# A change to a kernel

A Trainium2 kernel in raw Bass. Each change is traced through the code before it is run; then its result is given, and at the end why.

## The inputs

From the reference program:

~~~python
kernel_name = 'mk_decoder_preln_d2_seqx_r8_c6e62e'
~~~

The reference program's inputs, by name, type and shape:

~~~text
x: float32 [32, 128, 128]
ctx_1024: float32 [32, 128, 128]
L0_attn_w_q: float32 [128, 128]
L0_attn_w_k: float32 [128, 128]
L0_attn_w_v: float32 [128, 128]
L0_attn_w_o: float32 [128, 128]
L0_attn_rel_bias_table: float32 [32, 16]
L0_xattn_Wq: float32 [1024, 128]
L0_xattn_bq: float32 [1024]
L0_xattn_Wk: float32 [1024, 128]
L0_xattn_bk: float32 [1024]
L0_xattn_Wv: float32 [1024, 128]
L0_xattn_bv: float32 [1024]
L0_xattn_Wo: float32 [128, 1024]
L0_xattn_bo: float32 [128]
L0_ffn_Wg: float32 [128, 8]
L0_ffn_bg: float32 [8]
L0_ffn_W1: float32 [8, 128, 512]
L0_ffn_b1: float32 [8, 512]
L0_ffn_W2: float32 [8, 512, 128]
L0_ffn_b2: float32 [8, 128]
L0_ffn_gamma: float32 [128]
L0_ffn_beta: float32 [128]
L1_attn_w_q: float32 [1024, 128]
L1_attn_w_kv: float32 [128, 128]
L1_attn_w_out: float32 [128, 1024]
L1_attn_ln_g: float32 [128]
L1_attn_ln_b: float32 [128]
L1_attn_lno_g: float32 [128]
L1_attn_lno_b: float32 [128]
L1_xattn_Wq: float32 [128, 128]
L1_xattn_bq: float32 [128]
L1_xattn_Wk: float32 [128, 128]
L1_xattn_bk: float32 [128]
L1_xattn_Wv: float32 [128, 128]
L1_xattn_bv: float32 [128]
L1_xattn_Wo: float32 [128, 128]
L1_xattn_bo: float32 [128]
L1_ffn_expert_sel: float32 [64, 128]
L1_ffn_keys: float32 [64, 128, 128]
L1_ffn_values: float32 [64, 128, 128]
~~~

## The kernel

This version passes the check below. Parts that the changes do not touch are left out, as marked.

~~~python
from collections import namedtuple
from contextlib import ExitStack, contextmanager
import numpy as np
import concourse.bass as bass
from concourse import mybir
F32 = mybir.dt.float32
F16 = mybir.dt.float16
BF16 = mybir.dt.bfloat16
U32 = mybir.dt.uint32
I32 = mybir.dt.int32
ALU = mybir.AluOpType
ACT = mybir.ActivationFunctionType
AX_X = mybir.AxisListType.X
P = 128
NSEQ = 32
H = 16
DH = P // H
HG = 4
NG = H // HG
# ... lines 20 to 27 left out
    def __init__(self, nc, phase_name, name, slots, per_turn=1, credit=1):
        self.sem = [nc.alloc_semaphore(f"{phase_name}_{name}_{s}") for s in range(slots)]
        self.per_turn, self.credit = per_turn, credit
    def at(self, turn, item=0):
# ... lines 32 to 34 left out
    before = nc.snapshot_sems()
# ... lines 36 to 42 left out
def stages(nc, phase_name, slots, names, grouped=(), paired=()):
    made = {n: Stage(nc, phase_name, n, slots) for n in names}
    made.update({n: Stage(nc, phase_name, n, slots, 2) for n in paired})
    made.update({n: Stage(nc, phase_name, n, slots, NG, 2) for n in grouped})
    return named("Stages", made)
def open_stages(eng, *opened):
    for stage in opened:
        for s in stage.sem:
            eng.sem_inc(s, stage.credit)
class Steps:
    def __init__(self, eng, sem, turn=0, per_turn=0):
        self.eng, self.sem, self.turn, self.per_turn, self.n, self.base = eng, sem, turn, per_turn, 0, 0
    def mark(self, ins):
        ins.then_inc(self.sem, 1)
        self.n += 1
        return self.n
    def after(self, n=None):
# ... lines 60 to 65 stand in the diff
    def close(self):
        assert self.n == self.per_turn, self.n
def timetable(tasks, period, latency, slots):
    step, turn = 0.05, period * slots
    cells = round(period / step)
    busy, end, rows = {}, {}, {}
    for engine, stage, length, follows in tasks:
# ... lines 73 to 85 left out
        assert at * step <= turn, (stage, at * step, turn)
        name, group = stage if isinstance(stage, tuple) else (stage, None)
        for s in range(slots):
            at = first * step + s * period
            rows.setdefault(engine, []).append((at % turn, s, name, at >= turn, group))
    return {e: [(name, s, late, group) for _, s, name, late, group in sorted(r, key=lambda x: x[0])]
            for e, r in rows.items()}
def score_tasks(stage, length, engine, taken_by, taken_length, first, second):
    tasks = []
    for g in range(NG):
        follows = first if g == 0 else second if g == 1 else [(engine, (taken_by, g - 2))]
# ... lines 97 to 111 stand in the diff
        steps.leave(turns - 1)
    for name, s, late, group in order:
        if late:
            call(name, s, turns - 1, group)
def norm_stats(dve, steps, gate, x, stat, mom, done):
    steps.mark(dve.bn_stats(stat, x))
    steps.after()
    dve.sem_inc(gate, 1)
    steps.mark(dve.bn_aggr(mom, stat))
    steps.after()
    dve.tensor_scalar(mom[:, 1:2], mom[:, 1:2], EPS, None, ALU.add).then_inc(done, 1)
def hankel(scratch, part):
    base = scratch[part, :, 0:P]
    return bass.AP(tensor=base.tensor, offset=base.offset, ap=[[1, P], [NREL, H], [1, P]])
def layer0_attention(nc, a, xres, scratch, xs):
    SL = 4
    TURNS = NSEQ // SL
# ... lines 129 to 131 left out
    with phase(nc) as ctx:
        def sb(name, shape, dt=F32):
            return ctx.enter_context(nc.sbuf_tensor(name, shape, dt))
        def sem(name):
            return nc.alloc_semaphore(name)
# ... lines 137 to 158 left out
        xn, xt = sb("xn", [P, SL, P]), sb("xt", [P, SL, P])
# ... lines 160 to 191 left out
        order = timetable(
# ... lines 193 to 268 left out
        def _(pool):
# ... lines 270 to 288 left out
            def power(s, i, n):
# ... lines 290 to 294 left out
        def _(dve):
            open_stages(dve, t.var, t.xn, t.low, t.biased, t.nmx, t.colmax, t.ao, t.vo, t.x1)
            dve.wait_ge(w_in, 16 * 22)
            dve.tensor_scalar(wq[:, :], wq[:, :], DH ** -0.5, None, ALU.mult).then_inc(consts, 1)
# ... lines 299 to 309 left out
            dve.tensor_scalar(wqk[:, :], bank[1][0][:, 0:P], sc, None, ALU.mult).then_inc(fold_ready, 1)
            dve.tensor_scalar(ucol[:, :], bank[1][0][:, P:P + 1], sc, None, ALU.mult).then_inc(fold_ready, 1)
            dve.tensor_scalar(wr[:, :], ones[:, :], bank[1][0][:, P + 1:P + 2], sc, ALU.mult,
                              ALU.mult).then_inc(fold_ready, 1)
            dve.tensor_scalar(rows[:, 0:P], ones[0:1, :], bank[1][1][0:1, P:P + 1], sc, ALU.mult,
                              ALU.mult).then_inc(fold_ready, 1)
# ... lines 316 to 318 left out
            for part, copies in COPIES.items():
                for copy in copies:
                    dve.tensor_copy(pick[part][:, :, :, copy, :],
                                    ident[:, :].rearrange("p (g j d) -> p j g d", g=NG, j=HG)).then_inc(picks, 1)
            dve.wait_ge(x_in, 64)
            dve.wait_ge(table_ready, NG)
            steps = Steps(dve, vsteps)
            def norm(s, i, n):
# ... lines 327 to 334 left out
                dve.tensor_scalar(mom[:, s, 1:2], mom[:, s, 1:2], EPS, None,
                                  ALU.add).then_inc(t.var.sem[s], 1)
            def centre(s, i, n):
                dve.wait_ge(t.rstd.sem[s], i * 2 + (n + 2))
                dve.sem_inc(vgate, 1)
                dve.tensor_scalar(xn[:, s, :], xres[:, i * SL + s, :], mom[:, s, 0:1], rstd[:, s:s + 1],
                                  ALU.subtract, ALU.mult).then_inc(t.xn.sem[s], 1)
# ... lines 342 to 346 left out
            def biased(s, i, g):
                dve.wait_ge(t.sh_ps.sem[s], t.sh_ps.at(i, g))
                dve.tensor_tensor(eh[:, s, g * 512:(g + 1) * 512], bank[s][g % 2][:, :],
                                  btab[:, g * 512:(g + 1) * 512], ALU.add).then_inc(t.biased.sem[s], 1)
            def row_max(s, i, g):
# ... lines 352 to 355 left out
            def divide(s, i):
# ... lines 357 to 360 left out
                dve.tensor_tensor(ao[:, s, :].rearrange("p (h d) -> p h d", h=H), o[:, :, 0:DH],
                                  rcp[:, s, :].unsqueeze(2).to_broadcast([P, H, DH]),
                                  ALU.mult).then_inc(t.ao.sem[s], 1)
            def add1(s, i):
                dve.wait_ge(t.x1_ps.sem[s], t.x1_ps.at(i))
                dve.sem_inc(vgate, 1)
                dve.tensor_tensor(xres[:, i * SL + s, :], xres[:, i * SL + s, :], bank[s][1][:, 0:P],
                                  ALU.add).then_inc(t.x1.sem[s], 1)
# ... lines 369 to 372 left out
            def scale_v(s, i):
# ... lines 374 to 377 left out
                dve.tensor_scalar(vo[:, s, :], bank[s][1][:, 0:P], einv[:, s:s + 1], None,
                                  ALU.mult).then_inc(t.vo.sem[s], 1)
# ... lines 380 to 387 left out
        def _(act):
# ... lines 389 to 394 left out
            def turned(s, i, n):
                act.wait_ge(t.xt_ps.sem[s], i * 2 + (n + 2))
                act.copy(xt[:, s, :], bank[s][0][:, 0:P]).then_inc(t.xt.sem[s], 1)
# ... lines 398 to 441 left out
        def _(pe):
# ... lines 443 to 473 left out
            pe.wait_ge(table_ready, NG)
            def turn(s, i, n):
                pe.wait_ge(t.xn.sem[s], i * 2 + (n + 2))
                pe.transpose(bank[s][0][:, 0:P], xn[:, s, :], ident[:, :]).then_inc(t.xt_ps.sem[s], 1)
            def project(s, i):
                pe.wait_ge(t.xt.sem[s], i * 2 + 2)
# ... lines 480 to 522 left out
            def weigh(s, i, g):
                if g == 0:
                    pe.wait_ge(t.pt.sem[s], t.pt.at(i, NG - 1))
# ... lines 526 to 551 left out
            def ctx_scores(s, i):
                pe.wait_ge(t.cg.sem[s], t.cg.at(i, 1))
                pe.wait_ge(t.xt.sem[s], i * 2 + 3)
                pe.matmul(bank[s][0][:, 0:P], gk[:, s, :], xt[:, s, :], start=True, stop=False)
# ... lines 556 to 565 left out
                pe.matmul(bank[s][0][:, 0:P], ones3[:, :], row3[:, 2 * P:3 * P], start=False, stop=True
                          ).then_inc(t.x2_ps.sem[s], 1)
            run(pe, order["pe"], TURNS, {
# ... lines 569 to 575 stand in the diff
    TILES = SB * KEPT + E
    RING = 2
    TPT = RING * TG
    TURNS = TILES // TPT
    LEAD = 2
    UNITS, WR = 2 * E, 4
    QUAD, CR = 4, 2
    QUADS = NSEQ // QUAD
# ... lines 584 to 587 left out
    with phase(nc) as ctx:
        def sb(name, shape, dt=F32):
            return ctx.enter_context(nc.sbuf_tensor(f"e0_{name}", shape, dt))
        def sem(name):
            return nc.alloc_semaphore(f"e0_{name}")
        ident, wg, bg = sb("ident", [P, P]), sb("wg", [P, E]), sb("bg", [1, E])
        causal, number = sb("causal", [P, P]), sb("number", [P, 64])
        neghalf, onesf = sb("neghalf", [P, NSEQ]), sb("onesf", [1, P])
# ... lines 596 to 602 stand in the diff
        count, filled, tiles = sb("count", [E, 1]), sb("filled", [E, NSEQ]), sb("tiles", [E, 1])
        tiles_row, slots_row = sb("tiles_row", [E, P], BF16), sb("slots_row", [E, P], BF16)
        last_tile, past = sb("last_tile", [E, 1]), sb("past", [E, TILES], BF16)
        whose = sb("whose", [1, HALVES * TILES], I32)
# ... lines 607 to 616 stand in the diff
        bias3 = sb("bias3", [3, E, STRIDE], BF16)
        xg, yo = sb("xg", [P, RING, TG, P]), sb("yo", [P, RING, TG, P])
        xh, xl = sb("xh", [P, RING, TG * P], F16), sb("xl", [P, RING, TG * P], F16)
        hidden = sb("hidden", [P, 4, HID4])
        hh, hl = sb("hh", [P, 4, HID4], F16), sb("hl", [P, 4, HID4], F16)
        yg = sb("yg", [P, CR, QUAD, KEPT, P])
# ... lines 623 to 627 left out
        vsteps, var_ready, rstd_ready, xn_ready = sem("vsteps"), sem("var"), sem("rstd"), sem("xn")
        turned_ps, xt_ready, logits_ps = sem("turned_ps"), sem("xt"), sem("logits_ps")
# ... lines 630 to 632 left out
        address_ready, above_ready, share_ready = sem("address"), sem("above"), sem("share")
        scattered = [sem(f"scattered{h}") for h in range(HALVES)]
# ... lines 635 to 638 left out
        y_out = [sem(f"y_out{r}") for r in range(RING)]
        gathered = [sem(f"gathered{c}") for c in range(CR)]
        combined, nearly = sem("combined"), sem("nearly")
# ... lines 642 to 658 left out
        def _(sp):
# ... lines 660 to 675 left out
            for r in range(RING):
                sp.sem_inc(y_out[r], 16)
            def load(i, r):
                sp.wait_ge(rows_ps, i * RING + (r + 1))
                sp.dma_start(xg[:, r, :, :], rows_of(xs, i, r)).then_inc(rows_in[r], 16)
            def save(i, r):
                sp.wait_ge(y_ready, i * RING + (r + 1 + RING))
                sp.dma_start(rows_of(ys, i, r), yo[:, r, :, :]).then_inc(y_out[r], 16)
            for h in range(HALVES):
                sp.wait_ge(scattered[h], 16 * SB * KEPT)
# ... lines 686 to 689 left out
                with sp.Fori(h * TURNS, (h + 1) * TURNS - 1) as i:
                    for r in range(RING):
                        load(i + 1, r)
# ... lines 693 to 698 stand in the diff
            pool.memset(ones[:, :], 1.0).then_inc(consts_g, 1)
            pool.memset(onesf[:, :], 1.0).then_inc(consts_g, 1)
            pool.wait_ge(consts_g, 3)
            for h in range(HALVES):
# ... lines 703 to 715 left out
            for h in range(HALVES):
                pool.wait_ge(address_ready, h + 1)
                for q in range(h * SB, (h + 1) * SB):
                    for k in range(KEPT):
                        pool.indirect_dma_start(xs, bass.IndirectOffsetOnAxis(ap=address[:, q, k:k + 1], axis=0),
# ... lines 721 to 735 stand in the diff
        def _(dve):
            steps = Steps(dve, vsteps)
            def stats(h):
                for q in range(h * SB, (h + 1) * SB):
                    m = dve.bn_stats(stat[:, q, :], xres[:, q, :])
# ... lines 741 to 746 left out
                dve.tensor_scalar(mom[:, h * SB:(h + 1) * SB, 1], mom[:, h * SB:(h + 1) * SB, 1], EPS, None,
                                  ALU.add).then_inc(var_ready, 1)
            def centre(h):
                dve.wait_ge(rstd_ready, h + 1)
                for q in range(h * SB, (h + 1) * SB):
                    m = dve.tensor_scalar(xn[:, q, :], xres[:, q, :], mom[:, q, 0:1], rstd[:, q:q + 1],
                                          ALU.subtract, ALU.mult)
# ... lines 754 to 782 left out
            dve.tensor_scalar(edges[:, :], number[:, 0:NSEQ], float(P), None, ALU.mult).then_inc(consts, 1)
            dve.wait_ge(consts, 2)
            dve.tensor_tensor(upto_me[:, :], before_me[:, :], ident[:, :], ALU.add).then_inc(consts, 1)
# ... lines 786 to 809 left out
            def regions(h):
# ... lines 811 to 818 left out
                dve.tensor_scalar(slots_row[:, :], ones[0:E, :], tiles[:, 0:1], float(P), ALU.mult,
                                  ALU.mult).then_inc(tiles_ready, 1)
                dve.tensor_scalar(tiles_row[:, :], ones[0:E, :], tiles[:, 0:1], None, ALU.mult).then_inc(tiles_ready, 1)
# ... lines 822 to 828 left out
                dve.tensor_scalar(whose[:, h * TILES:(h + 1) * TILES], counts[0:1, 64 + h * TILES:64 + (h + 1) * TILES],
                                  float(E - 1), float(STRIDE), ALU.min, ALU.mult).then_inc(whose_ready, 1)
# ... lines 831 to 856 left out
            steps.mark(dve.tensor_reduce(gate[:, :, :], same[:, :, :, :], AX_X, ALU.add))
            steps.after()
            steps.mark(dve.tensor_tensor(gate[:, :, :], gate[:, :, :],
                                         gap[:, :].unsqueeze(2).to_broadcast([P, NSEQ, KEPT]), ALU.mult))
# ... lines 861 to 864 left out
            dve.sem_inc(combined, CR)
# ... lines 866 to 873 left out
            def results(i, t):
                if t % TG == TG - 1:
                    r = t // TG
                    dve.wait_ge(down_ps, i * TPT + (t + 1 + 4))
                    dve.wait_ge(y_out[r], i * 16 + 16)
                    dve.tensor_copy(yo[:, r, :, :].rearrange("p j d -> p (j d)"), bank[6 + r][:, :]).then_inc(y_ready, 1)
            def combine(b):
                dve.wait_ge(gathered[b % CR], 16 * QUAD * KEPT * (b // CR + 1))
# ... lines 882 to 889 stand in the diff
                m.then_inc(combined, 1)
            stream(dve, TURNS, x_low, hidden_low, results)
            for i in range(TURNS, 2 * TURNS):
# ... lines 893 to 900 stand in the diff
            def turned_rows(g):
                act.wait_ge(turned_ps, g + 1)
                if g > 1:
                    act.wait_ge(logits_ps, g - 1)
                act.copy(xt[:, g % 2, :], turned[g % 2][:, :]).then_inc(xt_ready, 1)
# ... lines 906 to 935 left out
        def _(pe):
# ... lines 937 to 1009 left out
            def down(i, t, v):
# ... lines 1011 to 1018 left out
                pe.matmul(out, ones[0:3, :], rows3[:, bass.ds(v + HID4, P)], start=False, stop=True).then_inc(down_ps, 1)
            def experts_of(first, n):
                return nc.values_load_multi_w_load_instructions(
                    whose[0:1, bass.ds(first, n)], engines=[mybir.EngineType.PE], min_val=0,
                    max_val=(E - 1) * STRIDE, skip_runtime_bounds_check_because="the table holds min(expert, 7)")[1]
            def turn(i, last):
# ... lines 1025 to 1029 left out
            pe.wait_ge(whose_ready, HALVES)
# ... lines 1031 to 1034 left out
            v = experts_of(0, LEAD)
            for t in range(LEAD):
                up(0, t, v[t])
# ... lines 1038 to 1050 stand in the diff
        def sem(name):
            return nc.alloc_semaphore(f"s1_{name}")
        wq, wk, wv = sb("wq", [P, HID]), sb("wk", [P, P]), sb("wv", [P, D])
# ... lines 1054 to 1061 left out
        y, xn, xt = sb("y", [P, SL, P]), sb("xn", [P, SL, P]), sb("xt", [P, SL, P])
        qth, qtl = sb("qth", [P, SL, HC, P], F16), sb("qtl", [P, SL, HC, P], F16)
        kth, ktl = sb("kth", [P, SL, P], F16), sb("ktl", [P, SL, P], F16)
        va = sb("va", [P, SL, D])
# ... lines 1066 to 1071 stand in the diff
            sem("w_in"), sem("consts_g"), sem("consts"), sem("vsteps"), sem("vgate"), sem("pgate"), sem("tgate"))
        t = stages(nc, "s1", SL, (
            "var", "rstd", "xn", "xt_ps", "xt", "qa_ps", "qb_ps", "qh", "ql", "kv_ps", "kv", "kl",
# ... lines 1075 to 1080 stand in the diff
        order = timetable(
            [("pool", ("shift", 0), 0.4, [])] +
            normed(0, [], "gain_and_add", 0.85) + normed(1, [("dve", ("gain_and_add", 0))], "centre", 0.4) +
            [("pool", ("shift", 1), 0.4, [("dve", ("centre", 1))])] +
            normed(2, [("dve", ("centre", 1))], "centre", 0.4) +
            [("pe", "turn", 0.3, [("dve", ("centre", 2))]),
             ("act", "turned", 0.45, [("pe", "turn")]),
# ... lines 1088 to 1092 left out
             ("dve", "keys_low", 0.35, [("act", "keys_values")])] +
            [task for pair in range(2) for task in (
                ("pe", ("scores", pair), 2.2, [("dve", "keys_low")] if pair == 0 else [("act", ("exps", 1))]),
                ("dve", ("row_max", 2 * pair), 0.7, [("pe", ("scores", pair))]),
                ("dve", ("row_max", 2 * pair + 1), 0.7, [("pe", ("scores", pair))]),
                ("act", ("exps", 2 * pair), 1.45, [("dve", ("row_max", 2 * pair))]),
                ("act", ("exps", 2 * pair + 1), 1.45, [("dve", ("row_max", 2 * pair + 1))]))] +
            [task for g in range(NG) for task in (
                ("dve", ("total", g), 0.9, [("act", ("exps", g))]),
                ("pool", ("scale", g), 1.2, [("dve", ("total", g))]))] +
            [task for g in range(NG) for task in (
                ("pe", ("turn_weights", g), 0.6,
                 [("pool", ("scale", g)), ("act", ("exps", g + 2) if g < 2 else ("weights", g - 2))]),
# ... lines 1106 to 1123 left out
        def _(pool):
# ... lines 1125 to 1128 left out
            def power(s, i, n):
# ... lines 1130 to 1132 left out
            def shift(s, i, n):
# ... lines 1134 to 1136 left out
                x = xres[:, i * SL + s, :]
                pool.tensor_tensor(x, x, rows[:, 2 * n + 1, :], ALU.add).then_inc(t.shifted.sem[s], 1)
            def scale(s, i, g):
                pool.wait_ge(t.rcp.sem[s], t.rcp.at(i, g))
# ... lines 1141 to 1147 stand in the diff
            dve.wait_ge(w_in, 16 * (NLOADS + 1))
            dve.wait_ge(consts_g, 1)
            dve.tensor_copy(identb[:, :], ident[:, :]).then_inc(consts, 1)
# ... lines 1151 to 1156 stand in the diff
                if n == 1:
                    dve.wait_ge(t.ffn_added.sem[s], t.ffn_added.at(i))
                if n == 2:
# ... lines 1160 to 1164 left out
            def centre(s, i, n):
                dve.wait_ge(t.rstd.sem[s], i * NORMS + (n + 2))
                dve.sem_inc(vgate, 1)
                done = t.x_normed if n == 1 else t.xn
                dve.tensor_scalar(xn[:, s, :], normed_rows(s, i, n), mom[:, s, 0:1], rstd[:, s:s + 1],
                                  ALU.subtract, ALU.mult).then_inc(done.sem[s], 1)
            def gain_and_add(s, i, n):
                x, which = xres[:, i * SL + s, :], n // 3
                dve.wait_ge(t.rstd.sem[s], i * NORMS + (n + 2))
                dve.sem_inc(vgate, 1)
                steps.mark(dve.scalar_tensor_tensor(y[:, s, :], normed_rows(s, i, n), mom[:, s, 0:1],
                                                    rows[:, 2 * which, :], ALU.subtract, ALU.mult))
                steps.after()
                dve.wait_ge(t.shifted.sem[s], t.shifted.at(i, which))
                added = dve.scalar_tensor_tensor(x, y[:, s, :], rstd[:, s:s + 1], x, ALU.mult, ALU.add)
# ... lines 1180 to 1188 left out
            def keys_low(s, i):
                dve.wait_ge(t.kv.sem[s], t.kv.at(i))
                dve.tensor_tensor(ktl[:, s, :], bank[s][1][:, 0:P], kth[:, s, :], ALU.subtract).then_inc(t.kl.sem[s], 1)
            def row_max(s, i, g):
# ... lines 1193 to 1196 left out
            def total_and_reciprocal(s, i, g):
                dve.wait_ge(t.e.sem[s], t.e.at(i, g))
                heads = slice(g * HG, (g + 1) * HG)
                steps.mark(dve.tensor_reduce(total[:, s, heads],
                                             ex[:, s, g * HG * P:(g + 1) * HG * P].rearrange("p (h k) -> p h k", h=HG),
                                             AX_X, ALU.add))
                steps.after()
# ... lines 1204 to 1210 stand in the diff
            act.wait_ge(w_in, 16 * (NLOADS + 1))
            def turned(s, i):
                act.wait_ge(t.xt_ps.sem[s], t.xt_ps.at(i))
                act.activation(xt[:, s, :], bank[s][0][:, 0:P], ACT.Identity, bias=bin_[:, 0:1],
                               scale=gin[:, 0:1]).then_inc(t.xt.sem[s], 1)
# ... lines 1216 to 1242 left out
        def _(pe):
# ... lines 1244 to 1248 left out
            def turn(s, i):
                pe.wait_ge(t.xn.sem[s], t.xn.at(i))
                pe.transpose(bank[s][0][:, 0:P], xn[:, s, :], ident[:, :]).then_inc(t.xt_ps.sem[s], 1)
            def queries(s, i):
                pe.wait_ge(t.xt.sem[s], t.xt.at(i))
# ... lines 1254 to 1308 left out
def layer1_cross_attention(nc, a, xres):
    SL = 4
    TURNS = NSEQ // SL
# ... lines 1312 to 1316 left out
    with phase(nc) as ctx:
        def sb(name, shape, dt=F32):
            return ctx.enter_context(nc.sbuf_tensor(f"c1_{name}", shape, dt))
        def sem(name):
            return nc.alloc_semaphore(f"c1_{name}")
# ... lines 1322 to 1330 left out
        xn, xt = sb("xn", [P, SL, P]), sb("xt", [P, SL, P])
# ... lines 1332 to 1352 left out
        order = timetable(
# ... lines 1354 to 1405 left out
        def _(pool):
# ... lines 1407 to 1412 left out
            def power(s, i):
# ... lines 1414 to 1416 left out
            def keep(s, i, g):
                pool.wait_ge(t.over.sem[s], t.over.at(i, g))
                pool.wait_ge(t.e.sem[s], t.e.at(i, g))
                pool.tensor_tensor(sc[:, s, g * 512:(g + 1) * 512].rearrange("p (h k) -> p h k", h=HG), over[:, s, :, :],
                                   ex[:, s, :].rearrange("p (h k) -> p h k", h=HG), ALU.mult).then_inc(t.kept.sem[s], 1)
            run(pool, order["pool"], TURNS, {"power": power, "keep": keep})
        @block.vector
        def _(dve):
# ... lines 1425 to 1429 left out
            dve.tensor_scalar(bq[:, :], bq[:, :], DH ** -0.5, None, ALU.mult).then_inc(parts_ready, 1)
            dve.wait_ge(parts_ready, 1)
            dve.wait_ge(picks, len(COPIES))
            for part, copies in COPIES.items():
                for copy in copies:
                    dve.tensor_copy(pick[part][:, :, :, copy, :],
                                    ident[:, :].rearrange("p (g j d) -> p j g d", g=NG, j=HG)).then_inc(picks, 1)
# ... lines 1437 to 1446 left out
            def norm(s, i):
                dve.sem_inc(vgate, 1)
                norm_stats(dve, steps, vgate, xres[:, i * SL + s, :], stat[:, s, :], mom[:, s, :], t.var.sem[s])
            def centre(s, i):
                dve.wait_ge(t.rstd.sem[s], t.rstd.at(i))
                dve.sem_inc(vgate, 1)
                dve.tensor_scalar(xn[:, s, :], xres[:, i * SL + s, :], mom[:, s, 0:1], rstd[:, s:s + 1],
                                  ALU.subtract, ALU.mult).then_inc(t.xn.sem[s], 1)
# ... lines 1455 to 1484 left out
            def divide(s, i):
# ... lines 1486 to 1489 left out
                dve.tensor_tensor(ao[:, s, :].rearrange("p (h d) -> p h d", h=H), o[:, :, 0:DH],
                                  rcp[:, s, :].unsqueeze(2).to_broadcast([P, H, DH]),
                                  ALU.mult).then_inc(t.ao.sem[s], 1)
            def add(s, i):
# ... lines 1494 to 1500 left out
        def _(act):
# ... lines 1502 to 1505 left out
            def turned(s, i):
# ... lines 1507 to 1509 left out
                act.copy(xt[:, s, :], bank[s][0][:, 0:P]).then_inc(t.xt.sem[s], 1)
# ... lines 1511 to 1550 left out
        def _(pe):
# ... lines 1552 to 1559 left out
            def turn(s, i):
                pe.wait_ge(t.xn.sem[s], t.xn.at(i))
                pe.wait_ge(ctx_in.sem[s], i * 16 + 17)
                pe.transpose(bank[s][1][:, 0:P], cx[:, s, :], ident[:, :]).then_inc(t.c_ps.sem[s], 1)
                pe.transpose(bank[s][0][:, 0:P], xn[:, s, :], ident[:, :]).then_inc(t.xt_ps.sem[s], 1)
            def project(s, i):
                pe.wait_ge(t.xt.sem[s], t.xt.at(i))
                pe.wait_ge(t.c.sem[s], t.c.at(i))
                pe.matmul(bank[s][1][:, 0:P], wq[:, :], xt[:, s, :], start=True, stop=True).then_inc(t.q_ps.sem[s], 1)
# ... lines 1569 to 1607 left out
            def weigh(s, i, g):
                if g == 0:
                    pe.wait_ge(t.pt.sem[s], t.pt.at(i, NG - 1))
# ... lines 1611 to 1633 left out
def layer1_experts(nc, a, xres, xs, ys, out):
    E, KEPT, TG, SB = 64, 4, 4, 8
    BANKS = NSEQ // SB
    HALVES = 2
    HSEQ, HBANKS = NSEQ // HALVES, BANKS // HALVES
    TILES = HSEQ * KEPT + E
    RING = 4
    TURNS = TILES // TG // RING
    XR, DR = 4, 2
    UNITS, WR = 2 * E // 4, 4
    QUAD, CR = 4, 2
    with phase(nc) as ctx:
        def sb(name, shape, dt=F32):
            return ctx.enter_context(nc.sbuf_tensor(f"e1_{name}", shape, dt))
        def sem(name):
            return nc.alloc_semaphore(f"e1_{name}")
# ... lines 1650 to 1654 left out
        xn, xt = sb("xn", [P, NSEQ, P]), sb("xt", [P, 2, TG * P])
# ... lines 1656 to 1665 left out
        address = sb("address", [P, NSEQ, KEPT], I32)
        same, gate = sb("same", [P, 2, KEPT, E]), sb("gate", [P, NSEQ, KEPT])
# ... lines 1668 to 1671 left out
        yg = sb("yg", [P, CR, QUAD, KEPT, P])
# ... lines 1673 to 1677 left out
        vsteps, var_ready, rstd_ready, xn_ready = sem("vsteps"), sem("var"), sem("rstd"), sem("xn")
        turned_ps, xt_ready, logits_ps, sel_ready = sem("turned_ps"), sem("xt"), sem("logits_ps"), sem("sel")
# ... lines 1680 to 1682 left out
        address_ready, gsteps = sem("address"), sem("gsteps")
        scattered = [sem(f"scattered{h}") for h in range(HALVES)]
# ... lines 1685 to 1688 left out
        y_out = [sem(f"y_out{r}") for r in range(RING)]
        gathered = [sem(f"gathered{c}") for c in range(CR)]
        combined, stored = sem("combined"), sem("stored")
# ... lines 1692 to 1712 left out
        def _(sp):
# ... lines 1714 to 1721 left out
            for r in range(RING):
                sp.sem_inc(y_out[r], 16)
            def load(i, r):
                sp.wait_ge(rows_ps, i * RING + (r + 1))
                sp.dma_start(xg[:, r, :, :], rows_of(xs, i, r)).then_inc(rows_in[r], 16)
            for h in range(HALVES):
                sp.wait_ge(scattered[h], 16 * HSEQ * KEPT)
# ... lines 1729 to 1733 left out
            for b in range(NSEQ // QUAD):
                sp.wait_ge(combined, CR + b + 1)
                sp.dma_start(out[QUAD * b:QUAD * b + QUAD].rearrange("s t c -> t s c"),
                             xres[:, QUAD * b:QUAD * b + QUAD, :]).then_inc(stored, 16)
            sp.wait_ge(stored, 16 * (NSEQ // QUAD))
        @block.gpsimd
        def _(pool):
# ... lines 1741 to 1743 left out
            def power(b):
# ... lines 1745 to 1749 left out
            for b in range(BANKS):
                pool.wait_ge(address_ready, b + 1)
                for q in range(b * SB, (b + 1) * SB):
                    for k in range(KEPT):
                        pool.indirect_dma_start(xs, bass.IndirectOffsetOnAxis(ap=address[:, q, k:k + 1], axis=0),
                                                xn[:, q, :], None).then_inc(scattered[b // HBANKS], 16)
            for b in range(NSEQ // QUAD):
                if b % (HSEQ // QUAD) == 0:
                    for r in range(RING):
                        pool.wait_ge(y_out[r], 16 * ((b // (HSEQ // QUAD) + 1) * TURNS + 1))
                pool.wait_ge(combined, b + 1)
                for q in range(QUAD):
                    for k in range(KEPT):
                        pool.indirect_dma_start(yg[:, b % CR, q, k, :], None, ys[0:(b // (HSEQ // QUAD) + 1) * TILES * P, :],
                                                bass.IndirectOffsetOnAxis(ap=address[:, b * QUAD + q, k:k + 1], axis=0)
                                                ).then_inc(gathered[b % CR], 16)
        @block.vector
        def _(dve):
            steps = Steps(dve, vsteps)
            def stats(b):
# ... lines 1770 to 1777 left out
                dve.tensor_scalar(mom[:, b * SB:(b + 1) * SB, 1], mom[:, b * SB:(b + 1) * SB, 1], EPS, None,
                                  ALU.add).then_inc(var_ready, 1)
# ... lines 1780 to 1811 left out
            dve.tensor_scalar(edges[:, :], number[:, 0:NSEQ], float(P), None, ALU.mult).then_inc(consts, 1)
            for k in range(TILES // E):
                dve.tensor_scalar(tile_no[:, k * E:(k + 1) * E], number[0:E, :], float(k * E), None,
                                  ALU.add).then_inc(consts, 1)
            dve.memset(earlier[:, :, 0, :], 0.0).then_inc(earlier_ready, 1)
            dve.wait_ge(consts, 2 + TILES // E)
            dve.tensor_tensor(upto_me[:, :], before_me[:, :], ident[:, :], ALU.add).then_inc(consts, 1)
# ... lines 1819 to 1848 left out
            def regions(h):
# ... lines 1850 to 1857 left out
                dve.tensor_scalar(slots_row[:, :], ones[0:E, :], tiles[:, 0:1], float(P), ALU.mult,
                                  ALU.mult).then_inc(tiles_ready, 1)
                dve.tensor_scalar(tiles_row[:, :], ones[0:E, :], tiles[:, 0:1], None, ALU.mult).then_inc(tiles_ready, 1)
# ... lines 1861 to 1868 left out
                dve.tensor_scalar(whose[:, h * TILES:(h + 1) * TILES], counts[0:1, 64 + h * TILES:64 + (h + 1) * TILES],
                                  float(E - 1), float(4 * P), ALU.min, ALU.mult).then_inc(whose_ready, 1)
# ... lines 1871 to 1888 left out
            def gates(i):
# ... lines 1890 to 1895 left out
                dve.tensor_tensor(same[:, :, :, :], same[:, :, :, :],
                                  sel[:, two, :].unsqueeze(2).to_broadcast([P, 2, KEPT, E]), ALU.mult).then_inc(gsteps, 1)
                dve.wait_ge(gsteps, i * 3 + 3)
                dve.tensor_reduce(gate[:, two, :], same[:, :, :, :], AX_X, ALU.add).then_inc(gsteps, 1)
# ... lines 1900 to 1912 left out
            def y_even(i, r):
                if r % 2 == 0:
                    dve.wait_ge(down_ps, i * RING + (r + 1 + XR))
                    dve.wait_ge(y_out[r], i * 16 + 16)
                    dve.tensor_copy(yo[:, r, :, :].rearrange("p j d -> p (j d)"), bank[4 + r % DR][:, :]
                                    ).then_inc(y_ready[0], 1)
            def combine(b):
                dve.wait_ge(gathered[b % CR], 16 * QUAD * KEPT * (b // CR + 1))
                for k in range(KEPT):
                    for q in range(QUAD):
                        n = b * QUAD + q
                        m = dve.scalar_tensor_tensor(xres[:, n, :], yg[:, b % CR, q, k, :], gate[:, n, k:k + 1],
                                                     xres[:, n, :], ALU.mult, ALU.add)
                    if k < KEPT - 1:
                        steps.mark(m)
                        steps.after()
                m.then_inc(combined, 1)
            dve.sem_inc(combined, CR)
# ... lines 1931 to 1950 left out
        def _(act):
            act.wait_ge(w_in, 64)
            def turned_rows(g):
# ... lines 1954 to 1956 left out
                act.copy(xt[:, g % 2, :], turned[g % 2][:, :]).then_inc(xt_ready, 1)
# ... lines 1958 to 1981 left out
            def y_odd(i, r):
                if r % 2:
                    act.wait_ge(down_ps, i * RING + (r + 1 + XR))
                    act.wait_ge(y_out[r], i * 16 + 16)
                    act.copy(yo[:, r, :, :].rearrange("p j d -> p (j d)"), bank[4 + r % DR][:, :]
                             ).then_inc(y_ready[1], 1)
                    for n in (r - 1, r):
                        act.wait_ge(y_ready[n % 2], i * (RING // 2) + (n // 2 + 1 + 2))
                        act.dma_start(rows_of(ys, i, n), yo[:, n, :, :]).then_inc(y_out[n], 16)
# ... lines 1991 to 1993 left out
        def _(pe):
# ... lines 1995 to 2038 left out
            for h in range(HALVES):
# ... lines 2040 to 2044 left out
                if h == 0:
                    pe.wait_ge(consts, 2 + TILES // E + 1)
# ... lines 2047 to 2077 left out
            def experts_of(i, r):
                return nc.values_load_multi_w_load_instructions(
                    whose[0:1, bass.ds((i * RING + r) * TG, TG)], engines=[mybir.EngineType.PE], min_val=0,
                    max_val=(E - 1) * 4 * P, skip_runtime_bounds_check_because="the table holds min(expert, 63)")[1]
            def turn(i, last):
# ... lines 2083 to 2095 left out
            for h in range(HALVES):
# ... lines 2097 to 2099 left out
                with pe.Fori(0, TURNS - 1) as i:
                    turn(i + h * TURNS, False)
                turn((h + 1) * TURNS - 1, True)
def decoder(nc, a, scratch, out):
    xs = nc.dram_tensor("slots_in", (256 * P, P), F32, kind="Internal").ap()
    ys = nc.dram_tensor("slots_out", (256 * P, P), F32, kind="Internal").ap()
# ... lines 2106 to 2113 stand in the diff
    n = -np.arange(-(P - 1), P)
    size = np.abs(n)
    large = 8 + (np.log(np.maximum(size, 1).astype(np.float32) / np.float32(8)) / np.float32(np.log(16.0))
# ... lines 2117 to 2130 left out
def tiled_heads(w):
    t = np.asarray(w).T.reshape(-1, NG, HG, 1, DH).transpose(0, 2, 1, 3, 4)
    return np.ascontiguousarray(np.broadcast_to(t, (len(t), HG, NG, REP, DH))).reshape(len(t), 4 * P)
# ... lines 2134 to 2173 left out
~~~

## The check

Each version is built for the chip and then run in the instruction-level simulator with its race detector on. The run must end, and the outputs must be finite and agree with the reference within bounds. A version can fail by a data race, a semaphore race, a deadlock, NaN or inf, wrong values, a read of memory that it has not written, or a refusal by the build. The simulator fills memory that was never written with NaN and refuses most reads of bytes that still belong to an earlier tile.

## Change 1, to the kernel above

~~~diff
--- before.py
+++ after.py
@@ -60,6 +60,8 @@
         self.eng.wait_ge(self.sem, self.turn * self.per_turn + (self.base + (n or self.n)))
     def enter(self, turn, per_turn):
         self.base, self.n, self.turn, self.per_turn = self.n, 0, turn, per_turn
+    def again(self, turn):
+        self.n, self.turn = 0, turn
     def leave(self, turns):
         assert self.n == self.per_turn, self.n
         self.base, self.n, self.turn, self.per_turn = self.base + turns * self.per_turn, 0, 0, 0
@@ -97,15 +99,23 @@
         tasks.append(("pe", (stage, g), length, follows))
         tasks.append((engine, (taken_by, g), taken_length, [("pe", (stage, g))]))
     return tasks
-def run(eng, order, turns, stages, steps=None, per_turn=0):
+def run(eng, order, turns, stages, steps=None, per_turn=0, written=0, beside=None):
     def call(name, s, i, group):
         stages[name](s, i) if group is None else stages[name](s, i, group)
     for name, s, late, group in order:
         if not late:
             call(name, s, 0, group)
-    with eng.Fori(1, turns) as i:
+    if steps:
+        steps.enter(0, per_turn)
+    for i in range(1, 1 + written):
         if steps:
-            steps.enter(i - 1, per_turn)
+            steps.again(i - 1)
+        for name, s, late, group in order:
+            call(name, s, i - 1 if late else i, group)
+            beside(name, s, i, group)
+    with eng.Fori(1 + written, turns) as i:
+        if steps:
+            steps.again(i - 1)
         for name, s, late, group in order:
             call(name, s, i - 1 if late else i, group)
     if steps:
@@ -569,7 +579,7 @@
                 "turn": turn, "project": project, "spread": spread, "value": value, "scores": scores, "turn_weights": turn_weights,
                 "weigh": weigh, "turn_heads": turn_heads, "turn_out": turn_out, "project_out": project_out,
                 "turn_ctx": turn_ctx, "ctx_keys": ctx_keys, "ctx_scores": ctx_scores, "ctx_weigh": ctx_weigh})
-def layer0_experts(nc, a, xres, acc, xs, ys):
+def layer0_experts(nc, a, xres, xn, address, gate, xs, ys):
     E, KEPT, TG, CH = 8, 2, 4, 4
     HALVES = 2
     SB = NSEQ // HALVES
@@ -596,7 +606,7 @@
         before_me, upto_me, ones = sb("before_me", [P, P], BF16), sb("upto_me", [P, P], BF16), sb("ones", [P, P], BF16)
         edges = sb("edges", [P, NSEQ])
         stat, mom, rstd = sb("stat", [P, NSEQ, 6]), sb("mom", [P, NSEQ, 2]), sb("rstd", [P, NSEQ])
-        xn, xt = sb("xn", [P, NSEQ, P]), sb("xt", [P, 2, TG * P])
+        xt = sb("xt", [P, 2, TG * P])
         logit, rest, top = sb("logit", [P, NSEQ, E]), sb("rest", [P, SB, E]), sb("top", [P, NSEQ, 8])
         mine = sb("mine", [P, NSEQ, E], BF16)
         held = sb("held", [P, HALVES, E], BF16)
@@ -607,10 +617,9 @@
         place, kept = sb("place", [P, NSEQ, E]), sb("kept", [P, NSEQ, 8])
         slot, slot_hi, slot_lo, slot_tile = (sb("slot", [P, SB, KEPT], I32), sb("slot_hi", [P, SB, KEPT], I32),
                                              sb("slot_lo", [P, SB, KEPT], I32), sb("slot_tile", [P, SB, KEPT], I32))
-        address = sb("address", [P, NSEQ, KEPT], I32)
         above, share = sb("above", [P, NSEQ, E]), sb("share", [P, NSEQ, E])
         gap, ratio, scale = sb("gap", [P, NSEQ]), sb("ratio", [P, NSEQ]), sb("scale", [P, NSEQ])
-        same, gate = sb("same", [P, NSEQ, KEPT, E]), sb("gate", [P, NSEQ, KEPT])
+        same = sb("same", [P, NSEQ, KEPT, E])
         staged, wts = sb("staged", [P, WR, HID4]), sb("wts", [P, E, 2, 2, HID4], F16)
         brow, left1, left2 = sb("brow", [E, HID4 + P]), sb("left1", [E, HID4 + P]), sb("left2", [E, HID4 + P])
         parts = [sb(f"part{k}", [E, HID4 + P], BF16) for k in range(3)]
@@ -693,6 +702,8 @@
                         save(i, r)
             for r in range(RING):
                 save(HALVES * TURNS - 1, r)
+            for r in range(RING):
+                sp.wait_ge(y_out[r], 16 * (HALVES * TURNS + 1))
         @block.gpsimd
         def _(pool):
             pool.memset(neghalf[:, :], -0.5).then_inc(consts_g, 1)
@@ -721,15 +732,13 @@
                                                 xn[:, q, :], None).then_inc(scattered[h], 16)
                     if q == SB - 2:
                         pool.sem_inc(nearly, 1)
-            for b in range(QUADS):
-                h = b // (QUADS // HALVES)
-                if b % (QUADS // HALVES) == 0:
-                    for r in range(RING):
-                        pool.wait_ge(y_out[r], 16 * ((h + 1) * TURNS + 1))
+            for r in range(RING):
+                pool.wait_ge(y_out[r], 16 * (TURNS + 1))
+            for b in range(QUADS // HALVES):
                 pool.wait_ge(combined, b + 1)
                 for q in range(QUAD):
                     for k in range(KEPT):
-                        pool.indirect_dma_start(yg[:, b % CR, q, k, :], None, ys[0:(h + 1) * TILES * P, :],
+                        pool.indirect_dma_start(yg[:, b % CR, q, k, :], None, ys[0:TILES * P, :],
                                                 bass.IndirectOffsetOnAxis(ap=address[:, b * QUAD + q, k:k + 1], axis=0)
                                                 ).then_inc(gathered[b % CR], 16)
         @block.vector
@@ -882,8 +891,8 @@
                 for k in range(KEPT):
                     for q in range(QUAD):
                         n = b * QUAD + q
-                        m = dve.scalar_tensor_tensor(acc[:, n, :], yg[:, b % CR, q, k, :], gate[:, n, k:k + 1],
-                                                     xn[:, n, :] if k == 0 else acc[:, n, :], ALU.mult, ALU.add)
+                        m = dve.scalar_tensor_tensor(xn[:, n, :], yg[:, b % CR, q, k, :], gate[:, n, k:k + 1],
+                                                     xn[:, n, :], ALU.mult, ALU.add)
                     if k < KEPT - 1:
                         steps.mark(m)
                         steps.after()
@@ -893,8 +902,6 @@
                 stream_turn(i, i == 2 * TURNS - 1, x_low, hidden_low, results)
                 if i > TURNS:
                     combine(i - TURNS - 1)
-            for b in range(TURNS - 1, QUADS):
-                combine(b)
         @block.scalar
         def _(act):
             act.wait_ge(w_in, 80)
@@ -1038,13 +1045,15 @@
             with pe.Fori(0, HALVES * TURNS - 1) as i:
                 turn(i, False)
             turn(HALVES * TURNS - 1, True)
-def layer1_self_attention(nc, a, xres, acc):
+def layer1_self_attention(nc, a, xres, acc, address, gate, ys):
     SL = 4
     TURNS = NSEQ // SL
     PERIOD = 17.0
     LATENCY = 0.5
     D = 64
     NORMS = 4
+    KEPT, GATHERS, HELD = 2, 4, 2
+    FIRST = NSEQ - GATHERS * SL
     with phase(nc) as ctx:
         def sb(name, shape, dt=F32):
             return ctx.enter_context(nc.sbuf_tensor(f"s1_{name}", shape, dt))
@@ -1066,6 +1075,7 @@
         nmx, ex = sb("nmx", [P, SL, H]), sb("ex", [P, SL, H * P])
         pt, total, rcp = sb("pt", [P, SL, H * P]), sb("total", [P, SL, H]), sb("rcp", [P, SL, H])
         aot = sb("aot", [P, SL, HC, P])
+        yg = sb("yg", [P, HELD, SL, KEPT, P])
         bank = [[ctx.enter_context(nc.psum_tensor(f"s1_bank{s}{b}", [P, 512], F32)) for b in range(2)]
                 for s in range(SL)]
         w_in, consts_g, consts, vsteps, vgate, pgate, tgate = (
@@ -1075,6 +1085,8 @@
             "aota", "aotb", "out_ps", "ffn_added", "x_normed"), ("s_ps", "nmx", "e", "rcp", "p", "pt_ps", "pt"),
                    ("shifted", "aot_ps"))
         NLOADS = 12
+        gathered = [sem(f"gathered{s}") for s in range(SL)]
+        half_combined, combined = sem("half_combined"), sem("combined")
         def normed(n, before, use, length):
             return [("dve", ("norm", n), 0.75, before), ("pool", ("power", n), 0.5, [("dve", ("norm", n))]),
                     ("dve", (use, n), length, [("pool", ("power", n))])]
@@ -1141,7 +1153,15 @@
                 e = ex[:, s, g * HG * P:(g + 1) * HG * P].rearrange("p (h k) -> p h k", h=HG)
                 pool.tensor_tensor(e, e, rcp[:, s, g * HG:(g + 1) * HG].unsqueeze(2).to_broadcast([P, HG, P]),
                                    ALU.mult).then_inc(t.p.sem[s], 1)
-            run(pool, order["pool"], TURNS, {"power": power, "shift": shift, "scale": scale})
+            def gather(name, s, i, g):
+                if name == "scale" and g % 2 and i <= GATHERS:
+                    n, k = (i - 1) * SL + s, g // 2
+                    if i > HELD:
+                        pool.wait_ge(combined, n - HELD * SL + 1)
+                    pool.indirect_dma_start(yg[:, i % HELD, s, k, :], None, ys[:, :], bass.IndirectOffsetOnAxis(
+                        ap=address[:, FIRST + n, k:k + 1], axis=0)).then_inc(gathered[s], 16)
+            run(pool, order["pool"], TURNS, {"power": power, "shift": shift, "scale": scale}, written=GATHERS + 1,
+                beside=gather)
         @block.vector
         def _(dve):
             open_stages(dve, t.var, t.xn, t.ql, t.kl, t.nmx, t.rcp, t.ffn_added, t.x_normed)
@@ -1151,6 +1171,17 @@
             dve.tensor_copy(mask[:, :, :], mask_f[:, :].unsqueeze(1).to_broadcast([P, HG, P])).then_inc(consts, 1)
             dve.tensor_scalar(wq[:, :], wq[:, :], 1.0 / D, None, ALU.mult).then_inc(consts, 1)
             steps = Steps(dve, vsteps)
+            def combine(name, s, i, g):
+                if name == "row_max" and g == NG - 1 and i > 1:
+                    n = (i - 2) * SL + s
+                    x = acc[:, FIRST + n, :]
+                    dve.wait_ge(gathered[s], 16 * KEPT * (i - 1))
+                    dve.scalar_tensor_tensor(x, yg[:, (i - 1) % HELD, s, 0, :], gate[:, FIRST + n, 0:1], x, ALU.mult,
+                                             ALU.add).then_inc(half_combined, 1)
+                    dve.wait_ge(half_combined, n + 1)
+                    dve.scalar_tensor_tensor(x, yg[:, (i - 1) % HELD, s, 1, :], gate[:, FIRST + n, 1:2], x, ALU.mult,
+                                             ALU.add).then_inc(combined, 1)
+                    dve.wait_ge(combined, n + 1)
             def normed_rows(s, i, n):
                 return (acc[:, i * SL + s, :], xres[:, i * SL + s, :], xn[:, s, :], bank[s][0][:, 0:P])[n]
             def norm(s, i, n):
@@ -1204,7 +1235,8 @@
                 dve.reciprocal(rcp[:, s, heads], total[:, s, heads]).then_inc(t.rcp.sem[s], 1)
             run(dve, order["dve"], TURNS, {
                 "norm": norm, "centre": centre, "gain_and_add": gain_and_add, "queries_low": queries_low,
-                "keys_low": keys_low, "row_max": row_max, "total": total_and_reciprocal}, steps, SL * 14)
+                "keys_low": keys_low, "row_max": row_max, "total": total_and_reciprocal}, steps, SL * 14,
+                written=GATHERS + 1, beside=combine)
         @block.scalar
         def _(act):
             open_stages(act, t.xt, t.qh, t.kv, t.e, t.pt, t.aota, t.aotb)
@@ -2106,8 +2138,9 @@
     with nc.sbuf_tensor("xres", [P, NSEQ, P], F32) as xres:
         layer0_attention(nc, a, xres, scratch, xs)
         with nc.sbuf_tensor("acc", [P, NSEQ, P], F32) as acc:
-            layer0_experts(nc, a, xres, acc, xs, ys)
-            layer1_self_attention(nc, a, xres, acc)
+            with nc.sbuf_tensor("address0", [P, NSEQ, 2], I32) as address, nc.sbuf_tensor("gate0", [P, NSEQ, 2], F32) as gate:
+                layer0_experts(nc, a, xres, acc, address, gate, xs, ys)
+                layer1_self_attention(nc, a, xres, acc, address, gate, ys[0:80 * P, :])
         layer1_cross_attention(nc, a, xres)
         layer1_experts(nc, a, xres, xs, ys, out)
 def relative_buckets():
~~~

### Trace

1. The diff in order.
 - `Steps.again`: sets `n` and `turn`, leaving `base` alone.
 - `run`: `enter(0, per_turn)` moves ahead of the loop. `written` trips are unrolled with a `beside` call after each stage, and `Fori(1 + written, turns)` does the rest.
 - `layer0_experts`: `xn`, `address` and `gate` become arguments, and three local tensors go.
 - sp: new waits on `y_out[r]` at the end.
 - pool: gathers cover only b = 0..3, from `ys[0:TILES * P]`.
 - dve: `combine` works in place on `xn`, and the tail loop goes.
 - `layer1_self_attention`: new `yg`, `gathered[s]`, `half_combined`, `combined`, a pool `gather` and a dve `combine`.
 - `decoder`: allocates `address0` and `gate0`, passes `acc` as `xn`, and passes `ys[0:80 * P, :]`.

2. `Steps`. The old `enter` ran once while tracing a `Fori` and took `base` from the prologue's `n`. The new `enter(0, per_turn)` does that once, and `again(i - 1)` then gives `after` the value (i-1)*per_turn + base + n. Trip 1 waits from base, trip 5 from base + 4*56. `leave(turns - 1)` still sees n = 56, and the dve's `combine` never calls `steps.mark`. The arithmetic holds.

3. Trip ranges. `sp.Fori(h * TURNS, (h + 1) * TURNS - 1)` followed by `save(HALVES * TURNS - 1, r)` shows an exclusive end. In self attention TURNS = 8, so the written trips are 1..5 and `Fori(6, 8)` gives 6 and 7. With `written=0` the extra loop is empty and `beside=None` is never called. Engines using different loop forms still issue the same turns.

4. The layer 0 split. TILES = 16*2 + 8 = 40, TPT = 8, TURNS = 5, QUADS = 8. The dve loop i = 5..9 combines b = 0..3, which is sequences 0..15. The pool gathers b = 0..3 after `y_out[r]` reaches 16*6, the end of half 0. Counts match, with `combined` seeded by CR = 2. Sequences 16..31 are left in `acc` as normalised rows.

5. Can the in-place write to `xn` overtake the scatter reading the same rows? The half 0 rows are loaded only after sp's `wait_ge(scattered[h], 16 * SB * KEPT)`, and the gather follows the saves of that half. The combine waits for `gathered`, so the scatter's reads are finished. The old first addend was also `xn[:, n, :]`, so the values agree. Later ks are separated by `steps.after()`.

6. Does `ys` hold half 1 before self attention gathers it? sp now waits for `16 * (HALVES * TURNS + 1)` = 176 per ring slot: the initial 16 plus ten saves. 80 tiles equal two halves of 40. `address0` and `gate0` live outside both phases and are written in layer 0 under those names.

7. Which sequences does the deferred combine serve? FIRST = 32 - 16 = 16. Trip 2, slot 0 gives n = 0, sequence 16, used in turn 4; trip 5, slot 3 gives n = 15, sequence 31, turn 7. Those norms come in later trips on the same dve, after `wait_ge(combined, n + 1)`. Placement is early enough. For `yg`, trip 1 writes half 1 and trip 2 reads `(i - 1) % HELD` = 1, so the buffers match.

8. What do the counting waits require? The dve does
 `...then_inc(half_combined, 1)`, then `dve.wait_ge(half_combined, n + 1)`, with n = (i - 2)*4 + s.
 `half_combined` is a new semaphore incremented only by this instruction, once per combine. The wait is met only if the combine numbered n is the (n+1)th to run. Within a trip the slots must therefore come in the order 0, 1, 2, 3. Does the timetable give that order for `("row_max", 3)`?

9. `timetable` places slot s at `first * step + s * period`, reduces it modulo `turn` = 17*4 = 68, and sorts by that value. The order 0,1,2,3 holds only if the first start is below 17. From 17 to below 34, slot 3 wraps round and the order is 3,0,1,2; later still it is 2,3,0,1 or 1,2,3,0.

10. Where does row_max 3 start? Printed lengths with LATENCY 0.5 per edge: norm 0 ends at 0.75, power 0 at 1.75, gain_and_add 0 at 3.1. Norm 1, power 1 and centre 1 end at about 6.25, norm 2 to centre 2 at about 9.4. `turn` ends near 10.2 and `turned` near 11.15. The query and key tasks between are left out, and even at zero length `keys_low` ends near 12. Scores 0 ends near 14.7, row_max 0 and 1 near 15.9 and 16.6. exps 0 and exps 1, 1.45 each on one engine, carry this to about 19.3. Scores 1, which follows exps 1, ends near 22, so row_max 3 cannot start before about 22.5. The placement body is left out, but its `latency` parameter and dependencies leave little other reading; contention only delays it. The assertion keeps the end at most 68, so the start cannot wrap to a full turn. Slot order 0,1,2,3 is excluded.

11. Run trip 2 with a start in [17, 34). The first `row_max` with g = 3 is slot 3, marked late. The stage gets i - 1, but `beside(name, s, i, group)` gets i = 2, so n = 0*4 + 3 = 3. `gathered[3]` reaches 32 from trip 1's two gathers. The first multiply-add raises `half_combined` to 1. The next line is `wait_ge(half_combined, 4)`. The other three increments sit behind it in the same dve stream, and no other engine makes them. The dve stops for ever, and the other engines then starve. With a start in [34, 51), slot 2 comes first: value 1 against a wait for 3, the same stop.

12. Is `gathered[s]` clean? Trip 2's gather for slot s is issued without waiting for the combine (`i > HELD` is false), while the dve waits for 32 on the same semaphore. Total 1 and scale 1 may precede row_max 3, so a third DMA's increment can be unordered with that wait. The Trainium skill's DMA page warns that two DMAs in flight sharing one semaphore can satisfy a wait early. Trip 1's gathers were issued a whole turn earlier, so actual miscounting is unlikely; whether the detector objects is a possibility, not a certainty.

13. Remaining operands: the indirect DMAs go from DRAM to SBUF on gpsimd. `scalar_tensor_tensor` takes SBUF operands and a [P,1] scalar from partition 0. `yg` adds 2*4*2*512 = 8192 bytes per partition; the total cannot be formed from the printed lines.

14. Weighing: the stop in step 11 follows from the rotated slot order on every schedule. The shared `gathered` semaphore is a second, possible fault. The forecast is a hang of the vector engine in trip 2 of self attention.

Verdict before the run: it deadlocks (chance of passing: 6 in 100).

### Result

The version deadlocked.

~~~text
DeadlockException: Deadlock detected!
simulate(): machine quiescent with 12 timeline(s) still parked — deadlock:
  Core 0: DVE waits for an instruction of its own.
  The program has branches, so an instruction said to be still to come may never run.
  Core 0: DVE is stuck at I-7896 (TensorScalarPtr, kernel.py:1182): s1_half_combined (Sem215) is 1 and must be >= 3. DVE I-7977 (TensorScalarPtr, kernel.py:1179) would add 1, but comes 48 instructions after this wait, on the same engine; 14 more instructions would add to it.
  Core 0: SP is stuck at I-11183 (EventSemaphore, just after kernel.py:1134): barrier_Pool_Activation_PE_DVE_SP_release (Sem97) is 0 and must be >= 1. PL I-11186 (EventSemaphore) would add 4, but comes 315 instructions after I-6719, where PL is stuck; 8 more instructi
~~~

## Trying a fix

Step 11 holds, in its slot-2-first case: `s1_half_combined` is 1 against 3, waiting at line 1182, with later adds behind it on the DVE. Counts must be per slot, `combined` included. Step 12's shared `gathered[s]` needs one semaphore per held buffer. The message's SP part is cut.

~~~diff
--- before.py
+++ after.py
@@ -1086,6 +1086,7 @@
                    ("shifted", "aot_ps"))
         NLOADS = 12
-        gathered = [sem(f"gathered{s}") for s in range(SL)]
-        half_combined, combined = sem("half_combined"), sem("combined")
+        gathered = [[sem(f"gathered{b}_{s}") for s in range(SL)] for b in range(HELD)]
+        half_combined = [sem(f"half_combined{s}") for s in range(SL)]
+        combined = [sem(f"combined{s}") for s in range(SL)]
         def normed(n, before, use, length):
             return [("dve", ("norm", n), 0.75, before), ("pool", ("power", n), 0.5, [("dve", ("norm", n))]),
@@ -1158,7 +1159,7 @@
                     n, k = (i - 1) * SL + s, g // 2
                     if i > HELD:
-                        pool.wait_ge(combined, n - HELD * SL + 1)
+                        pool.wait_ge(combined[s], i - HELD)
                     pool.indirect_dma_start(yg[:, i % HELD, s, k, :], None, ys[:, :], bass.IndirectOffsetOnAxis(
-                        ap=address[:, FIRST + n, k:k + 1], axis=0)).then_inc(gathered[s], 16)
+                        ap=address[:, FIRST + n, k:k + 1], axis=0)).then_inc(gathered[i % HELD][s], 16)
             run(pool, order["pool"], TURNS, {"power": power, "shift": shift, "scale": scale}, written=GATHERS + 1,
                 beside=gather)
@@ -1176,11 +1177,11 @@
                     n = (i - 2) * SL + s
                     x = acc[:, FIRST + n, :]
-                    dve.wait_ge(gathered[s], 16 * KEPT * (i - 1))
+                    dve.wait_ge(gathered[(i - 1) % HELD][s], 16 * KEPT * (i // HELD))
                     dve.scalar_tensor_tensor(x, yg[:, (i - 1) % HELD, s, 0, :], gate[:, FIRST + n, 0:1], x, ALU.mult,
-                                             ALU.add).then_inc(half_combined, 1)
-                    dve.wait_ge(half_combined, n + 1)
+                                             ALU.add).then_inc(half_combined[s], 1)
+                    dve.wait_ge(half_combined[s], i - 1)
                     dve.scalar_tensor_tensor(x, yg[:, (i - 1) % HELD, s, 1, :], gate[:, FIRST + n, 1:2], x, ALU.mult,
-                                             ALU.add).then_inc(combined, 1)
-                    dve.wait_ge(combined, n + 1)
+                                             ALU.add).then_inc(combined[s], 1)
+                    dve.wait_ge(combined[s], i - 1)
             def normed_rows(s, i, n):
                 return (acc[:, i * SL + s, :], xres[:, i * SL + s, :], xn[:, s, :], bank[s][0][:, 0:P])[n]
~~~

In trips 2 to 5 each slot's counts reach 1 to 4 whatever the slot order. Each buffer's `gathered` wait asks 32, 32, 64, 64, and its reuse in trips 3 and 4 follows the combine that waited for the first filling. Ten more semaphores are needed; Sem215 in the message suggests that they fit in 256. A fault later in the self attention phase may still show, but the printed operands give no sign of one. Chance of passing: 82 in 100.

The patched version passed the check.

The run confirms that per-slot counts end the deadlock; the patched version was not run on a chip. The patch cures the fault and gives up no part of the change. The try says that the shared `gathered[s]` "needs one semaphore per held buffer"; that is not proven. No run reported it, none tested that split alone, and whether step 12's unordered increment can occur rests on left-out timetable lines. "Counts must be per slot" is too strict: one counter whose targets follow the order in which the DVE issues the combines would end this deadlock too. The figures 32, 32, 64, 64 are one slot's waits in trips 2 to 5; each buffer's semaphore is asked for 32 and then 64.

## Why change 1 failed

A wait cannot be met by increments that stand behind it in its own engine's stream, so a target taken from an item's number needs that many increments from ahead of the wait in that stream or from elsewhere; here there is no elsewhere. The rule comes from the code and the message. Before the change, `combine` ran with b in rising order and counted once per b, outside any timetable. A chip would hang too (not run): the Trainium skill's page on debugging hangs names unsatisfiable semaphore waits as a cause.

The trace in hindsight. The forecast was right. Steps 9 to 11 decided it: the run took step 11's second case, and its first, slot 3 against a wait for 4, did not occur.

Step 8 is false in "met only if the combine numbered n is the (n+1)th to run": `wait_ge` is also met when that combine runs later. Its conclusion stands for every trip: for all the waits to be met, no combine may run earlier than its number, and that leaves only the rising order, so 0, 1, 2, 3 within each trip.

Step 10 rested on the left-out placement body and left-out tasks; its lower bound of 22.5 agrees with the result.

Step 12's shared `gathered[s]` was not reported in any run shown. The patched version splits it by buffer, so its pass does not settle whether the shared form was a race.

To carry over. When a wait computes its target from an item's number on a counter shared by several slots, check that the engine's scheduled order, after the timetable wraps, issues the items in that numbering.
